# A change to a kernel

A Trainium2 kernel in Tile. Each change is traced through the code before it is run; then its result is given, and at the end why.

## The inputs

From the reference program:

~~~python
kernel_name = 'mk_conv_preact_d4_conv_nchw128_c5f77c'
~~~

The reference program's inputs, by name, type and shape:

~~~text
x: float32 [8, 128, 56, 56]
L0_conv_W_qkv: float32 [128, 384]
L0_conv_b_qkv: float32 [384]
L0_conv_lepe_w: float32 [128, 1, 3, 3]
L0_conv_lepe_b: float32 [128]
L0_conv_W_o: float32 [128, 128]
L0_conv_b_o: float32 [128]
L1_conv_gamma: float32 [128]
L1_conv_beta: float32 [128]
L1_conv_w_in: float32 [256, 128]
L1_conv_b_in: float32 [256]
L1_conv_w_ih: float32 [512, 256]
L1_conv_b_ih: float32 [512]
L1_conv_w_hh: float32 [512, 512]
L1_conv_b_hh: float32 [512]
L1_conv_w_out: float32 [128, 512]
L1_conv_b_out: float32 [128]
L2_conv_w3: float32 [128, 128, 3, 3]
L2_conv_w1: float32 [128, 128]
L2_conv_b: float32 [128, 128]
L3_conv_w1: float32 [128, 128, 3, 3]
L3_conv_w2: float32 [128, 128, 3, 3]
L3_conv_gamma1: float32 [128]
L3_conv_beta1: float32 [128]
L3_conv_mean1: float32 [128]
L3_conv_var1: float32 [128]
L3_conv_gamma2: float32 [128]
L3_conv_beta2: float32 [128]
L3_conv_mean2: float32 [128]
L3_conv_var2: float32 [128]
~~~

## The kernel

This version passes the check below. Parts that the changes do not touch are left out, as marked.

~~~python
import itertools
from contextlib import ExitStack
import numpy as np
import concourse.bass as bass
import concourse.tile as tile
from concourse import mybir
from concourse._compat import with_exitstack
F32 = mybir.dt.float32
I32 = mybir.dt.int32
U32 = mybir.dt.uint32
AF = mybir.ActivationFunctionType
ALU = mybir.AluOpType
AX = mybir.AxisListType
PSUM = bass.MemoryType.PSUM
P = 128
B = 8
HW = 56
NPX = HW * HW
NW = 7
WS = 8
NWIN = NW * NW
WPX = WS * WS
BLK = NW * WPX
NBLK = NPX // BLK
TOPK = 4
QSCALE = 128.0 ** -0.5
RIN, RH = 256, 512
KI, KH = RIN // P, RH // P
PW = HW + 2
EPS = 1e-5
NCH = 21
# ... lines 32 to 34 left out
CL = P // 4
SEAM = 4e-6
@with_exitstack
def conv_stack_kernel(ctx: ExitStack, tc: tile.TileContext, a: dict, out: bass.AP):
    nc = tc.nc
    const = ctx.enter_context(tc.tile_pool(name="const", bufs=1))
    xpool = ctx.enter_context(tc.tile_pool(name="x", bufs=1))
    small = ctx.enter_context(tc.tile_pool(name="small", bufs=2))
    dram = ctx.enter_context(tc.tile_pool(name="dram", bufs=1, space=bass.MemoryType.DRAM))
    X = xpool.tile([P, B, NPX], F32, name="X")
    xkeep = dram.tile([B, P, NPX], F32, name="xkeep")
    def load_const(name, shape, pool=None):
# ... lines 47 to 51 left out
    gavg = load_const("gavg", [P, P])
# ... lines 53 to 55 left out
    eps = const.tile([P, 1], F32, name="eps")
    nc.vector.memset(eps, EPS)
    def inv_std(var, n, name):
        sd = small.tile([P, n], F32, name=f"sd_{name}", tag=f"sd{n}")
        nc.scalar.activation(sd, var, AF.Sqrt, bias=eps)
# ... lines 61 to 63 left out
    def channel_stats(b, mv, name):
        st = small.tile([P, NBLK, 6], F32, name=f"st_{name}", tag="st")
        for i in range(NBLK):
            nc.vector.bn_stats(st[:, i, :], X[:, b, i * BLK : (i + 1) * BLK])
        nc.vector.bn_aggr(mv, st.rearrange("p i s -> p (i s)"))
    def group_stats(mean, var, n, psum, tag, name):
        pm = psum.tile([P, n], F32, name=f"pm_{name}", tag=tag)
        nc.tensor.matmul(pm, gavg, mean, start=True, stop=True)
        gm = small.tile([P, n], F32, name=f"gm_{name}", tag=f"gm{n}")
# ... lines 73 to 78 left out
        pv = psum.tile([P, n], F32, name=f"pv_{name}", tag=tag)
        nc.tensor.matmul(pv, gavg, e, start=True, stop=True)
        return gm, d, pv
    def group_norm(b, psum, tag, name, mv=None):
        if mv is None:
            mv = small.tile([P, 2], F32, name=f"mv_{name}", tag="mv")
            channel_stats(b, mv, name)
        gm, _, pv = group_stats(mv[:, 0:1], mv[:, 1:2], 1, psum, tag, name)
        _, r = inv_std(pv, 1, name)
        return gm, r
    with ExitStack() as l0:
# ... lines 90 to 92 left out
        win = l0.enter_context(tc.tile_pool(name="win", bufs=2))
# ... lines 94 to 128 left out
        w3 = const.tile([3 * CL, 3, 4, CL], F32, name="w3")
# ... lines 130 to 132 left out
        w1 = const.tile([P, P], F32, name="w1")
# ... lines 134 to 136 left out
        bsum = const.tile([P, 1], F32, name="bsum")
# ... lines 138 to 143 left out
        bn = []
# ... lines 145 to 155 left out
        qs, ks, selrs, v3s, lepes, os_, st1, norms = {}, {}, {}, {}, {}, {}, {}, {}
        later = []
        def fill(pe, end=None, scalar=False):
# ... lines 159 to 164 left out
        def measure(b):
            st = norms[b] = {}
            mv = small.tile([P, 2], F32, name=f"mv0_{b}", tag="mv0", bufs=3)
            stt = small.tile([P, NBLK, 6], F32, name=f"st0_{b}", tag="st0", bufs=3)
            def stats(i):
                nc.vector.bn_stats(stt[:, i, :], X[:, b, i * BLK : (i + 1) * BLK])
                if i == NBLK - 1:
                    nc.vector.bn_aggr(mv, stt.rearrange("p i s -> p (i s)"))
            def mean_mm():
                st["pm"] = psum(b, [P, 1], f"pm0_{b}")
                nc.tensor.matmul(st["pm"], gavg, mv[:, 0:1], start=True, stop=True)
            def mean_end():
                st["gm"] = small.tile([P, 1], F32, name=f"gm0_{b}", tag="gm0", bufs=4)
                nc.vector.tensor_copy(st["gm"], st["pm"])
                d = small.tile([P, 1], F32, name=f"d0_{b}", tag="d0")
                nc.vector.tensor_sub(d, mv[:, 0:1], st["gm"])
                st["e"] = small.tile([P, 1], F32, name=f"e0_{b}", tag="e0")
                nc.vector.tensor_mul(st["e"], d, d)
                nc.vector.tensor_add(st["e"], st["e"], mv[:, 1:2])
            def var_mm():
                st["pv"] = psum(b, [P, 1], f"pv0_{b}")
                nc.tensor.matmul(st["pv"], gavg, st["e"], start=True, stop=True)
            def var_end():
                st["sd"] = small.tile([P, 1], F32, name=f"sd0_{b}", tag="sd0", bufs=4)
                nc.scalar.activation(st["sd"], st["pv"], AF.Sqrt, bias=eps)
            return stats, fill(mean_mm, mean_end), fill(var_mm, var_end, True)
        def preparation(b):
# ... lines 192 to 198 left out
            def normal(i):
                if i == 0:
                    invert()
                wins = slice(i * NW, (i + 1) * NW)
                nc.vector.tensor_scalar(
                    xw[:, wins, :].rearrange("p j (u v) -> p j u v", v=WS),
                    X[:, b, i * BLK : (i + 1) * BLK].rearrange("p (u j v) -> p j u v", u=WS, v=WS),
                    st["gm"], st["r"], ALU.subtract, ALU.mult,
                )
                nc.vector.tensor_reduce(xm[:, wins], xw[:, wins, :], AX.X, ALU.add)
# ... lines 209 to 239 left out
            def pixels_end(n):
                w0, pv = 8 * n, st["vp", n]
# ... lines 242 to 255 left out
                    nc.tensor.matmul(st["pw"][:, s], wqkv[:, s * P : (s + 1) * P], xm, start=True, stop=True)
# ... lines 257 to 260 left out
                    nc.vector.tensor_scalar(t, st["pw"][:, s], mul, bias, ALU.mult, ALU.add)
# ... lines 262 to 284 left out
        def queries(b, i):
# ... lines 286 to 289 left out
            def end():
# ... lines 291 to 296 left out
        def neighbours(b, i):
            t = strip.tile([3 * CL, 4, (WS + 2) * PW], F32, name=f"v3_{b}_{i}", tag="v3", bufs=1)
            flat = vimg[b % 2].rearrange("(g c) u v -> c g (u v)", c=CL)
# ... lines 300 to 305 left out
        def depthwise(b, i):
            st = {}
            def mm():
                rows = v3s.pop((b, i)).rearrange("p g (u v) -> p g u v", v=PW)
# ... lines 310 to 316 left out
            def end():
# ... lines 318 to 326 left out
        def project(b, i):
            st, cols = {}, slice(i * BLK, (i + 1) * BLK)
            def mm():
                st["py"] = ps_p.tile([P, BLK], F32, name=f"py_{b}_{i}", tag="pp")
# ... lines 331 to 333 left out
            def end():
                nc.vector.scalar_tensor_tensor(X[:, b, cols], st["py"], bo, X[:, b, cols], ALU.add, ALU.add)
# ... lines 336 to 343 left out
        def gather(W):
            b, w = divmod(W, NWIN)
            i, j = divmod(w, NW)
            _, idx = nc.values_load_multi_w_load_instructions(
                selrs[b][0:1, w * TOPK : (w + 1) * TOPK],
                engines=[mybir.EngineType.Pool, mybir.EngineType.SP],
                min_val=0, max_val=NWIN - 1,
                skip_runtime_bounds_check_because="indices of maxima over 49 values, clamped to 48",
# ... lines 352 to 367 left out
        def scores(p):
            s_ = pairs[p] = dict(
# ... lines 370 to 382 left out
        def maxima(p, g):
            s_ = pairs[p]
            nc.vector.tensor_reduce(s_["nmax"][:, g, :], s_["s"][g], AX.X, ALU.max, negate=True)
        def exponentials(p, o, gs):
            s_ = pairs[p]
# ... lines 388 to 402 left out
        def turn(W):
            s_ = wins[W]
# ... lines 405 to 408 left out
            s_["eT"] = [win.tile([P, 4, P], F32, name=f"eT_{W}_{c}", tag=f"eT{c}") for c in range(2)]
            nc.vector.tensor_copy(s_["eT"][0], pt[0])
            nc.scalar.copy(s_["eT"][1], pt[1])
        def values(p):
# ... lines 413 to 415 left out
            for o in range(2):
                s_ = wins[2 * p + o]
# ... lines 418 to 425 left out
        def spread(p):
            pairs[p]["d"] = win.tile([P, 2, 2 * WPX], F32, name=f"d_{p}", tag="d", bufs=1)
            nc.scalar.copy(pairs[p]["d"], pairs[p]["po"][:, :, 1])
        def divide(p):
            s_ = pairs.pop(p)
            for o in range(2):
                W = 2 * p + o
# ... lines 433 to 440 left out
                dst = os_[b, i].rearrange("p h u v -> p (h u) v")[:, :, j * WS : (j + n) * WS]
# ... lines 442 to 449 left out
        stats, mean, var = measure(0)
# ... lines 451 to 454 left out
        normal, keys, image, pixels, means, route = preparation(0)
# ... lines 456 to 464 left out
        END, FIRST = B * NWIN // 2, -2
# ... lines 466 to 471 left out
        def job(ready, due, get, scalar=False, size=ONE):
# ... lines 473 to 504 left out
        for p in range(FIRST, END + 6):
# ... lines 506 to 510 left out
            one = two = None
            for t in ready:
# ... lines 513 to 515 left out
                if not one and not scalar:
                    one = t
                elif not two:
                    two = t
                if one and two or two and two[5] == LONG and len(ready) < 12:
                    break
            plan[p] = (one, two, light)
# ... lines 523 to 526 left out
        ET = mybir.EngineType
        with tc.manual_schedule(engines={ET.PE, ET.Activation, ET.DVE, ET.Pool}):
            for p in range(FIRST, END + 6):
                now, then = 0 <= p < END, 0 <= p + 1 < END
                one, two, light = (t and t[3]() for t in plan[p])
                E, O = 2 * p + 2, 2 * p + 1
                if then:
# ... lines 534 to 540 left out
                for W in (2 * p - 2, 2 * p - 1):
                    b, w = divmod(W, NWIN)
                    if 0 <= b < B and w % NW == NW - 1:
                        join(b, w // NW)
                if then:
# ... lines 546 to 548 left out
                if one:
                    one[0]()
                    one[1]()
                if now:
                    turn(O)
                if then:
                    maxima(p + 1, 2)
                    maxima(p + 1, 3)
                    exponentials(p + 1, 1, (0, 1))
                    exponentials(p + 1, 0, (2, 3))
                    exponentials(p + 1, 1, (2, 3))
                early = two and not one
                if early:
                    two[0]()
                if now:
                    values(p)
                    spread(p)
                if two and not early:
                    two[0]()
                for f in hooks.get(p, ()):
                    f()
                if two:
                    two[1]()
                if then:
                    divisors(p + 1)
                    turn(E)
                if now:
                    divide(p)
# ... lines 577 to 603 stand in the diff
            nc.vector.tensor_add(bine[:, m : m + 1], pb, bin_[:, m : m + 1])
        mean = c1.tile([P, B], F32, name="mean1")
        nc.vector.tensor_copy(mean, mv1[:, :, 0])
        var = c1.tile([P, B], F32, name="var1")
        nc.vector.tensor_copy(var, mv1[:, :, 1])
        gm, d, pv = group_stats(mean, var, B, ps_1, "pa", "l1")
        sd, r = inv_std(pv, B, "l1")
        t = c1.tile([P, B], F32, name="t1")
        nc.vector.tensor_mul(t, d, r)
        mu = c1.tile([P, 1], F32, name="mu1")
        nc.vector.tensor_reduce(mu, t, AX.X, ALU.add)
        nc.vector.tensor_scalar(mu, mu, 1.0 / B, None, ALU.mult)
        nc.vector.tensor_scalar(t, t, mu, None, ALU.subtract)
        nc.vector.tensor_mul(t, t, t)
        vr = c1.tile([P, B], F32, name="vr1")
        nc.vector.tensor_mul(vr, var, r)
        nc.vector.tensor_mul(vr, vr, r)
        nc.vector.tensor_add(vr, vr, t)
        vb = c1.tile([P, 1], F32, name="vb1")
        nc.vector.tensor_reduce(vb, vr, AX.X, ALU.add)
# ... lines 624 to 632 stand in the diff
        row = fast.enter_context(tc.tile_pool(name="row", bufs=2))
        ps_r = fast.enter_context(tc.tile_pool(name="ps_r", bufs=2, space=PSUM))
        ps_a = fast.enter_context(tc.tile_pool(name="ps_a", bufs=2, space=PSUM))
        def pieces(t):
# ... lines 637 to 643 stand in the diff
        def known(s):
            return s - TC if s >= TC else None
        def prepare(s):
            xn = row.tile([P, 2, NCH, B], F32, name=f"xn_{s}", tag="xn")
            for t in range(2):
                c, src = pieces(pixel(s) + t)
                if c:
                    nc.gpsimd.memset(xn[:, t, :c], 0.0)
                nc.gpsimd.tensor_tensor(
                    xn[:, t, c:], src,
                    ctr.rearrange("p (o b) -> p o b", o=1).broadcast_to((P, NCH - c, B)), ALU.subtract,
                )
                nc.gpsimd.tensor_tensor(
                    xn[:, t, c:], xn[:, t, c:],
                    scl.rearrange("p (o b) -> p o b", o=1).broadcast_to((P, NCH - c, B)), ALU.mult,
                )
            inp = row.tile([P, KI, 2, NCH, B], F32, name=f"inp_{s}", tag="inp")
            for m in range(KI):
                pi = ps_a.tile([P, 2, NCH, B], F32, name=f"pi_{s}_{m}", tag="pi")
                nc.tensor.matmul(pi, win_t[:, m * P : (m + 1) * P], xn, start=True, stop=True)
                th = row.tile([P, 2, NCH, B], F32, name=f"th_{s}_{m}", tag="th")
                nc.scalar.activation(th, pi, AF.Tanh, bias=bine[:, m : m + 1])
                nc.vector.scalar_tensor_tensor(
                    inp[:, m], pi, bine[:, m : m + 1], th, ALU.add, ALU.subtract,
                )
            return inp
        def recall(s):
            g = row.tile([P, KH, NCH, B], F32, name=f"g_{s}", tag="g", bufs=4)
            nc.sync.dma_start(g, kept[known(s)])
            return g
        def step(s, x, prev, hs, between=None):
            ps = [ps_r.tile([P, 2, NCH, B], F32, name=f"ps_{s}_{f}", tag=f"ps{f}") for f in range(2)]
            fresh = known(s) is None
            def mm(f, ks, h):
                for i in range(2):
                    m = 2 * f + i
                    for k in ks:
                        w = whh[:, k, m * P : (m + 1) * P] if h else wih[:, k, m * P : (m + 1) * P]
                        src = prev[k // 2][:, (s - 1) % 2, k % 2] if h else x[:, k, s % 2]
                        nc.tensor.matmul(
                            ps[f][:, i], w, src, start=(i == 0 and k == 0 and h != fresh),
                            stop=(k == KH - 1 if h else k == KI - 1 and (s < WARM or not prev)),
                            skip_group_check=True,
                        )
            if fresh:
                for f in range(2):
                    mm(f, range(KI), False)
            if s < WARM:
                g = row.tile([P, KH, NCH, B], F32, name=f"gk_{s}", tag="gk", bufs=4)
                for m in range(KH):
                    nc.vector.tensor_scalar(g[:, m], ps[m // 2][:, m % 2], bg[:, m : m + 1], None, ALU.add)
                nc.sync.dma_start(kept[s], g)
            if prev:
                for f in range(2):
                    mm(f, (0, 1), True)
            for f in range(2):
                if prev:
                    mm(f, (2, 3), True)
                if fresh:
                    for i in range(2):
                        m = 2 * f + i
                        nc.scalar.activation(hs[f][:, s % 2, i], ps[f][:, i], AF.Tanh, bias=bg[:, m : m + 1])
                else:
                    v = row.tile([P, 2, NCH, B], F32, name=f"v_{s}_{f}", tag=f"v{f}")
                    nc.vector.tensor_tensor(v, ps[f], x[:, 2 * f : 2 * f + 2], ALU.add)
                    nc.scalar.activation(hs[f][:, s % 2], v, AF.Tanh)
        def outputs(s, hs):
            po = ps_a.tile([P, 2, NCH, B], F32, name=f"po_{s}", tag="po")
            def part(ks):
                for k in ks:
                    nc.tensor.matmul(po, wout[:, k, :], hs[k // 2][:, :, k % 2], start=(k == 0), stop=(k == KH - 1))
            def end():
                part((2, 3))
                for t in range(2):
                    c, dst = pieces(pixel(s) + t)
                    nc.vector.scalar_tensor_tensor(dst, po[:, t, c:], bout, dst, ALU.add, ALU.add)
            return [lambda: part((0, 1)), end]
        with tc.manual_schedule(engines={mybir.EngineType.PE}):
            END = WARM + TC
            x, prev, todo = prepare(0), None, []
            for s in range(0, END, 2):
                hs = [row.tile([P, 2, 2, NCH, B], F32, name=f"hs{f}_{s}", tag=f"hs{f}", bufs=3) for f in range(2)]
                for t in range(2):
                    if known(s) is not None:
                        x = recall(s + t)
                    if todo:
                        todo.pop(0)()
                    step(s + t, x, hs if t else prev, hs)
                    if t == 0 and s + 2 < END and known(s + 2) is None:
                        nxt = prepare(s + 2)
                if pixel(s) + 2 == LEAD and s >= WARM:
                    for f in range(2):
                        nc.gpsimd.memset(hs[f][:, 1, :, 0, :], 0.0)
                x, prev = nxt, hs
                if s >= WARM:
                    todo = outputs(s, hs)
                if s + 2 == WARM:
                    first = [row.tile([P, 2, 2, NCH, B], F32, name=f"first{f}", tag=f"hs{f}", bufs=3) for f in range(2)]
                    for f in range(2):
                        nc.vector.tensor_copy(first[f][:, 1, :, 1:, :], hs[f][:, 1, :, : NCH - 1, :])
                        nc.gpsimd.memset(first[f][:, 1, :, 0, :], 0.0)
                        nc.gpsimd.tensor_copy(seam[:, 2 * f : 2 * f + 2], hs[f][:, 1, :, : NCH - 1, :])
                    prev = first
            for part in todo:
# ... lines 748 to 922 stand in the diff
        seq = st.enter_context(tc.tile_pool(name="seq", bufs=1))
        row = st.enter_context(tc.tile_pool(name="seqrow", bufs=2))
        ps_r = st.enter_context(tc.tile_pool(name="sps_r", bufs=1, space=PSUM))
        ps_h = st.enter_context(tc.tile_pool(name="sps_h", bufs=1, space=PSUM))
        ps_a = st.enter_context(tc.tile_pool(name="sps_a", bufs=2, space=PSUM))
        _sequential_rnn(tc, a, X, seq, row, ps_r, ps_h, ps_a, win_t, wih, whh, wout, bine, bg, bout, ctr, scl)
def _sequential_rnn(tc, a, X, c1, row, ps_r, ps_h, ps_a, win_t, wih, whh, wout, bine, bg, bout, ctr, scl):
    nc = tc.nc
    xg = [c1.tile([P, HW, KH, B], F32, name=f"xg{i}", tag=f"xg{i}") for i in range(2)]
    hs = [
        [c1.tile([P, HW, 2, 32], F32, name=f"hs{i}{f}", tag=f"hs{i}{f}") for f in range(2)]
        for i in range(2)
    ]
    for h in hs[0] + hs[1]:
        nc.gpsimd.memset(h, 0.0)
    hsum = c1.tile([P, B], F32, name="hsum")
    nc.sync.dma_start(hsum, a["hsum"])
    RB = HW * B
    uid = itertools.count()
    def gate_inputs(off, dst):
        u = next(uid)
        state = {}
        def norm():
            xn = row.tile([P, HW, B], F32, name=f"xn_{u}", tag="xn")
            view = xn.rearrange("p t b -> p b t")
            nc.gpsimd.tensor_tensor(
                view, X[:, :, bass.ds(off, HW)],
                ctr.rearrange("p (b o) -> p b o", o=1).broadcast_to((P, B, HW)), ALU.subtract,
            )
            nc.gpsimd.tensor_tensor(
                xn, xn, scl.rearrange("p (o b) -> p o b", o=1).broadcast_to((P, HW, B)), ALU.mult
            )
            state["xn"] = xn.rearrange("p t b -> p (t b)")
            state["inp"] = row.tile([P, KI, RB], F32, name=f"inp_{u}", tag="inp")
        def shrink(m):
            pi = ps_a.tile([P, RB], F32, name=f"pi_{u}_{m}", tag="pa")
            nc.tensor.matmul(pi, win_t[:, m * P : (m + 1) * P], state["xn"], start=True, stop=True)
            th = row.tile([P, RB], F32, name=f"th_{u}_{m}", tag="th")
            nc.scalar.activation(th, pi, AF.Tanh, bias=bine[:, m : m + 1])
            nc.vector.scalar_tensor_tensor(
                state["inp"][:, m, :], pi, bine[:, m : m + 1], th, ALU.add, ALU.subtract
            )
        def gate_mm(m, k):
            if k == 0:
                state[m] = ps_a.tile([P, HW, B], F32, name=f"pg_{u}_{m}", tag="pa")
            nc.tensor.matmul(
                state[m].rearrange("p t b -> p (t b)"),
                wih[:, k, m * P : (m + 1) * P], state["inp"][:, k, :],
                start=(k == 0), stop=(k == KI - 1),
            )
            if k == KI - 1:
                nc.scalar.activation(dst[:, :, m, :], state[m], AF.Identity, bias=bg[:, m : m + 1])
        steps = [norm] + [lambda m=m: shrink(m) for m in range(KI)]
        steps += [lambda m=m, k=k: gate_mm(m, k) for m in range(KH) for k in range(KI)]
        return steps
# ... lines 978 to 990 left out
    def recur(i, between):
# ... lines 992 to 994 left out
        for t in range(HW):
            src, at = (hs[i], t - 1) if t else (hs[1 - i], HW - 1)
# ... lines 997 to 1003 left out
            for f in range(2):
                part = row.tile([P, RH // 2], F32, name=f"part_{u}_{t}_{f}", tag=f"part{f}")
# ... lines 1006 to 1014 left out
        for step in todo:
# ... lines 1016 to 1019 left out
        for step in outputs(off + HW, hs[1]):
            step()
    for step in gate_inputs(0, xg[0]):
# ... lines 1023 to 1028 left out
def _layouts(inputs):
    g = {k: np.asarray(v) for k, v in inputs.items()}
    ch = np.arange(P)
    one = np.float32
    same = ORDER[:, None] % 4 == ORDER[None, :] % 4
    conv = lambda w: w[ORDER][:, ORDER].transpose(1, 2, 3, 0).reshape(P, 9, P)
    w3 = conv(g["L2_conv_w3"]).reshape(4, CL, 3, 3, 4, CL)
# ... lines 1036 to 1085 left out
~~~

## The check

Each version is built for the chip and then run in the instruction-level simulator with its race detector on. The run must end, and the outputs must be finite and agree with the reference within bounds. A version can fail by a data race, a semaphore race, a deadlock, NaN or inf, wrong values, a read of memory that it has not written, or a refusal by the build. The simulator fills memory that was never written with NaN and refuses most reads of bytes that still belong to an earlier tile. Tile gives a tile its slot at its first write; tiles of one tag take their slots in the order in which the code first writes them, while other ready work may be reordered; a deadlock over slots is found when the kernel is built. The race detector takes semaphore waits and drains, with what follows from them, as order. Queue order serves between TensorE's matmuls and transposes, except in the row-tile case below; on another engine it does not order a compute instruction's write after an earlier compute instruction's read, whatever the distance. It also counts as data races, when nothing orders them, two engines on one PSUM bank and 32-partition quadrant, reads included; two matmuls from different row tiles of one tiling mode into one bank and quadrant; and two Pool instructions in which different Q7 cores both read or both write the same 16 partitions, the cores being counted from each operand's start partition. A wait on an engine's compute instruction covers its earlier compute instructions. Most reads of SBUF or PSUM bytes last written under another tensor's name are refused, padding included.

## Change 1, to the kernel above

~~~diff
--- before.py
+++ after.py
@@ -577,27 +577,25 @@
                 if light:
                     light[0]()
                     light[1]()
+    keep = ctx.enter_context(tc.tile_pool(name="keep", bufs=1))
+    root = keep.tile([P, 1], F32, name="root")
+    broken = keep.tile([1, 1], I32, name="broken")
+    seams = ExitStack()
+    seam = seams.enter_context(tc.tile_pool(name="seams", bufs=1)).tile([P, KH, NCH - 1, B], F32, name="seam")
     with ExitStack() as l1:
         c1 = l1.enter_context(tc.tile_pool(name="c1", bufs=1))
         pre = ExitStack()
         ps_1 = pre.enter_context(tc.tile_pool(name="ps_1", bufs=1, space=PSUM))
-        win_t = c1.tile([P, RIN], F32, name="win_t")
-        nc.sync.dma_start(win_t, a["w_in_t"])
-        wih = c1.tile([P, KI, RH], F32, name="wih")
-        nc.sync.dma_start(wih, a["w_ih_t"].rearrange("(k p) h -> p k h", p=P))
-        whh = c1.tile([P, KH, RH], F32, name="whh")
-        nc.sync.dma_start(whh, a["w_hh_t"].rearrange("(k p) h -> p k h", p=P))
-        wout = c1.tile([P, KH, P], F32, name="wout")
-        nc.sync.dma_start(wout, a["w_out_t"].rearrange("(k p) o -> p k o", p=P))
-        def vec(name, n):
-            t = c1.tile([P, n], F32, name=f"v_{name}", tag=f"v_{name}")
+        win_t, wih, whh, wout = rnn_weights(nc, c1, a)
+        def vec(name, n, pool=c1):
+            t = pool.tile([P, n], F32, name=f"v_{name}", tag=f"v_{name}")
             nc.sync.dma_start(t, a["L1_conv_" + name].rearrange("(c p) -> p c", p=P))
             return t
-        gamma, beta, bout = vec("gamma", 1), vec("beta", 1), vec("b_out", 1)
+        gamma, beta, bout = vec("gamma", 1), vec("beta", 1), vec("b_out", 1, keep)
         bin_, bih, bhh = vec("b_in", KI), vec("b_ih", KH), vec("b_hh", KH)
-        bg = c1.tile([P, KH], F32, name="bg")
+        bg = keep.tile([P, KH], F32, name="bg")
         nc.vector.tensor_add(bg, bih, bhh)
-        bine = c1.tile([P, KI], F32, name="bine")
+        bine = keep.tile([P, KI], F32, name="bine")
         for m in range(KI):
             pb = ps_1.tile([P, 1], F32, name=f"pbeta_{m}", tag="pa")
             nc.tensor.matmul(pb, win_t[:, m * P : (m + 1) * P], beta, start=True, stop=True)
@@ -624,9 +622,9 @@
         nc.vector.tensor_scalar(vb, vb, 1.0 / B, None, ALU.mult)
         _, rb = inv_std(vb, 1, "l1b")
         nc.vector.tensor_mul(rb, rb, gamma)
-        scl = c1.tile([P, B], F32, name="scl")
+        scl = keep.tile([P, B], F32, name="scl")
         nc.vector.tensor_scalar(scl, r, rb, None, ALU.mult)
-        ctr = c1.tile([P, B], F32, name="ctr")
+        ctr = keep.tile([P, B], F32, name="ctr")
         nc.vector.scalar_tensor_tensor(ctr, sd, mu, gm, ALU.mult, ALU.add)
         pre.close()
         fast = ExitStack()
@@ -637,7 +635,6 @@
             c = 0 if t >= LEAD else 1
             at = c * TC + t - LEAD
             return c, X[:, :, at : at + (NCH - 1 - c) * TC + 1 : TC].rearrange("p b c -> p c b")
-        seam = row.tile([P, KH, NCH - 1, B], F32, name="seam", bufs=1)
         kept = dram.tile([WARM, P, KH, NCH, B], F32, name="kept")
         def pixel(s):
             return TC - WARM + s if s < WARM else s - WARM
@@ -748,175 +745,276 @@
                 part()
         for f in range(2):
             part = seam[:, 2 * f : 2 * f + 2]
-            nc.vector.tensor_sub(part, prev[f][:, 1, :, : NCH - 1, :], part)
-        nc.vector.tensor_mul(seam, seam, seam)
-        nc.vector.tensor_scalar(seam, seam, SEAM * SEAM, None, ALU.is_le)
-        held = c1.tile([P, 1], F32, name="held")
-        nc.vector.tensor_reduce(held, seam.rearrange("p k c b -> p (k c b)"), AX.X, ALU.min)
-        ones = c1.tile([P, 1], F32, name="ones")
-        nc.vector.memset(ones, 1.0)
-        pn = ps_a.tile([1, 1], F32, name="pn", tag="pi")
-        nc.tensor.matmul(pn, held, ones, start=True, stop=True)
-        broken = c1.tile([1, 1], I32, name="broken")
-        nc.vector.tensor_scalar(broken, pn, P - 0.5, None, ALU.is_lt)
+            nc.gpsimd.tensor_sub(part, prev[f][:, 1, :, : NCH - 1, :], part)
+        nc.gpsimd.tensor_mul(seam, seam, seam)
+        nc.gpsimd.tensor_scalar(seam, seam, SEAM * SEAM, None, ALU.is_le)
+        nc.scalar.activation(root, eps, AF.Sqrt)
         fast.close()
-        flag = nc.values_load(broken[0:1, 0:1], min_val=0, max_val=1,
-                              skip_runtime_bounds_check_because="the result of a comparison")
-        with tc.If(flag > 0):
-            for b in range(B):
-                nc.sync.dma_start(X[:, b, :], xkeep[b])
-            sequential_rnn(tc, a, X, c1, win_t, wih, whh, wout, bine, bg, bout, ctr, scl)
-    with ExitStack() as l2:
-        c2 = l2.enter_context(tc.tile_pool(name="c2", bufs=1))
-        ps_g = l2.enter_context(tc.tile_pool(name="ps_g", bufs=2, space=PSUM))
-        def padded(pool, name, shape):
-            p = pool.tile(shape, F32, name=name, tag=name)
-            if len(shape) == 3:
-                nc.gpsimd.memset(p[:, 0:PW:PW - 1, :], 0.0)
-                nc.gpsimd.memset(p[:, :, 0:PW:PW - 1], 0.0)
-            else:
-                nc.gpsimd.memset(p[:, :, 0:PW:PW - 1, :], 0.0)
-            return p
-        def normed(b, pad, name, mv=None):
-            gm, r = group_norm(b, ps_g, "pg", name, mv)
-            nc.vector.tensor_scalar(
-                pad[:, 1 : 1 + HW, 1 : 1 + HW], X[:, b, :].rearrange("p (u v) -> p u v", v=HW),
-                gm, r, ALU.subtract, ALU.mult,
-            )
-            return gm, r
-        p2 = ExitStack()
-        pool2 = p2.enter_context(tc.tile_pool(name="pool2", bufs=1))
-        ps_c = p2.enter_context(tc.tile_pool(name="ps_c", bufs=4, space=PSUM))
-        pads2 = [padded(pool2, f"pad{i}", [P, PW, PW]) for i in range(2)]
-        g3 = pool2.tile([3 * CL, 4, PW * PW], F32, name="g3")
-        CH = (0, 18, 34, 50, PW)
-        def spread(b):
-            pad = pads2[b % 2]
-            normed(b, pad, f"l2_{b}")
-            flat = pad.rearrange("p u v -> p (u v)")
-            for lo, hi in zip(CH, CH[1:]):
+    def convolutions(held=None):
+        with ExitStack() as l2:
+            c2 = l2.enter_context(tc.tile_pool(name="c2", bufs=1))
+            few = l2.enter_context(tc.tile_pool(name="few", bufs=2))
+            ps_g = l2.enter_context(tc.tile_pool(name="ps_g", bufs=2, space=PSUM))
+            def padded(pool, name, shape):
+                p = pool.tile(shape, F32, name=name, tag=name)
+                if len(shape) == 3:
+                    nc.gpsimd.memset(p[:, 0:PW:PW - 1, :], 0.0)
+                    nc.gpsimd.memset(p[:, :, 0:PW:PW - 1], 0.0)
+                else:
+                    nc.gpsimd.memset(p[:, :, 0:PW:PW - 1, :], 0.0)
+                return p
+            pad3 = padded(c2, "pad3", [P, PW, PW])
+            p2 = ExitStack()
+            pool2 = p2.enter_context(tc.tile_pool(name="pool2", bufs=1))
+            ps_c = p2.enter_context(tc.tile_pool(name="ps_c", bufs=4, space=PSUM))
+            pads = [pad3, padded(pool2, "pad2", [P, PW, PW])]
+            g3 = pool2.tile([3 * CL, 4, PW * PW], F32, name="g3")
+            rows3 = g3.rearrange("p r (u v) -> p r u v", v=PW)
+            CH = (0, 18, 34, 50, PW)
+            class Norm:
+                def __init__(self, b, name):
+                    self.b, self.name = b, name
+                    self.mv = few.tile([P, 2], F32, name=f"mv_{name}", tag="mv2", bufs=3)
+                    self.st = few.tile([P, NBLK, 6], F32, name=f"st_{name}", tag="st2")
+                def stats(self, i):
+                    nc.vector.bn_stats(self.st[:, i, :], X[:, self.b, i * BLK : (i + 1) * BLK])
+                    if i == NBLK - 1:
+                        nc.vector.bn_aggr(self.mv, self.st.rearrange("p i s -> p (i s)"))
+                def mean_mm(self):
+                    self.pm = ps_g.tile([P, 1], F32, name=f"pm_{self.name}", tag="pg")
+                    nc.tensor.matmul(self.pm, gavg, self.mv[:, 0:1], start=True, stop=True)
+                def mean_end(self):
+                    self.gm = few.tile([P, 1], F32, name=f"gm_{self.name}", tag="gm2")
+                    nc.vector.tensor_copy(self.gm, self.pm)
+                    self.e = few.tile([P, 1], F32, name=f"e_{self.name}", tag="e2")
+                    nc.vector.tensor_sub(self.e, self.mv[:, 0:1], self.gm)
+                    nc.vector.tensor_mul(self.e, self.e, self.e)
+                    nc.vector.tensor_add(self.e, self.e, self.mv[:, 1:2])
+                def var_mm(self):
+                    self.pv = ps_g.tile([P, 1], F32, name=f"pv_{self.name}", tag="pg")
+                    nc.tensor.matmul(self.pv, gavg, self.e, start=True, stop=True)
+                def root(self):
+                    self.sd = few.tile([P, 1], F32, name=f"sd_{self.name}", tag="sd2")
+                    nc.scalar.activation(self.sd, self.pv, AF.Sqrt, bias=eps)
+                def normal(self, cs):
+                    if cs[0] == 0:
+                        self.r = few.tile([P, 1], F32, name=f"r_{self.name}", tag="r2")
+                        nc.vector.reciprocal(self.r, self.sd)
+                    lo, hi = max(CH[cs[0]], 1), min(CH[cs[-1] + 1], PW - 1)
+                    nc.vector.tensor_scalar(
+                        pads[self.b % 2][:, lo:hi, 1 : 1 + HW],
+                        X[:, self.b, (lo - 1) * HW : (hi - 1) * HW].rearrange("p (u v) -> p u v", v=HW),
+                        self.gm, self.r, ALU.subtract, ALU.mult,
+                    )
+            def spread(b, c):
+                flat = pads[b % 2].rearrange("p u v -> p (u v)")
+                lo, hi = CH[c] * PW, CH[c + 1] * PW
                 for r in range(4):
                     for k in range(3):
-                        n = (hi - lo) * PW - (k if hi == PW else 0)
-                        queue = nc.sync if (r + k) % 2 == 0 else nc.scalar
-                        queue.dma_start(
-                            g3[k * CL : (k + 1) * CL, r, lo * PW : lo * PW + n],
-                            flat[r * CL : (r + 1) * CL, lo * PW + k : lo * PW + k + n],
-                        )
-        def layer2(b):
-            pad = pads2[b % 2]
-            rows = g3.rearrange("p r (u v) -> p r u v", v=PW)
-            for i in range(NBLK):
-                cols = slice(i * BLK, (i + 1) * BLK)
-                pc = ps_c.tile([P, WS, HW], F32, name=f"pc2_{b}_{i}", tag="pc")
+                        n = hi - lo - (k if hi == PW * PW else 0)
+                        dst = g3[k * CL : (k + 1) * CL, r, lo : lo + n]
+                        src = flat[r * CL : (r + 1) * CL, lo + k : lo + k + n]
+                        if r == k:
+                            nc.scalar.copy(dst, src)
+                        else:
+                            (nc.sync, nc.gpsimd)[(r + k) % 2].dma_start(dst, src)
+            pcs = {}
+            def within(n):
+                i = n % NBLK
+                pcs[n] = ps_c.tile([P, WS, HW], F32, name=f"pc2_{n}", tag="pc")
                 for dy in range(3):
                     for r in range(4):
                         nc.tensor.matmul(
-                            pc[r * CL : (r + 1) * CL], w3[:, dy, r, :],
-                            rows[:, r, i * WS + dy : i * WS + dy + WS, :HW], start=(dy == 0), stop=False,
+                            pcs[n][r * CL : (r + 1) * CL], w3[:, dy, r, :],
+                            rows3[:, r, i * WS + dy : i * WS + dy + WS, :HW], start=(dy == 0), stop=False,
                         )
+            def between(n):
+                b, i = divmod(n, NBLK)
                 nc.tensor.matmul(
-                    pc, w1, pad[:, 1 + i * WS : 1 + (i + 1) * WS, 1 : 1 + HW], start=False, stop=True
-                )
+                    pcs[n], w1, pads[b % 2][:, 1 + i * WS : 1 + (i + 1) * WS, 1 : 1 + HW], start=False, stop=True
+                )
+            def add(n):
+                b, i = divmod(n, NBLK)
+                cols = slice(i * BLK, (i + 1) * BLK)
                 nc.vector.scalar_tensor_tensor(
-                    X[:, b, cols], pc.rearrange("p u v -> p (u v)"), bsum, X[:, b, cols], ALU.add, ALU.add
-                )
-        def transformed(name):
-            w = pool2.tile([P, 9, P], F32, name=f"t_{name}", tag="t")
-            nc.scalar.dma_start(w, a[name])
-            u = c2.tile([P, 3, 4, P], F32, name=f"u_{name}", tag=f"u_{name}")
-            g = w.rearrange("p (y x) o -> p y x o", x=3)
-            nc.vector.tensor_copy(u[:, :, 0, :], g[:, :, 0, :])
-            nc.vector.tensor_copy(u[:, :, 3, :], g[:, :, 2, :])
-            both = pool2.tile([P, 3, P], F32, name=f"s_{name}", tag="wsum")
-            nc.vector.tensor_add(both, g[:, :, 0, :], g[:, :, 2, :])
-            nc.vector.tensor_add(u[:, :, 1, :], both, g[:, :, 1, :])
-            nc.vector.tensor_sub(u[:, :, 2, :], both, g[:, :, 1, :])
-            nc.vector.tensor_scalar(u[:, :, 1:3, :], u[:, :, 1:3, :], 0.5, None, ALU.mult)
-            return u
-        spread(0)
-        ua, ub = transformed("w1c_t"), transformed("w2c_t")
-        for b in range(B):
-            layer2(b)
-            if b + 1 < B:
-                spread(b + 1)
-        p2.close()
-        c3 = l2.enter_context(tc.tile_pool(name="c3", bufs=1))
-        blk = l2.enter_context(tc.tile_pool(name="blk", bufs=2))
-        ps_w = l2.enter_context(tc.tile_pool(name="ps_w", bufs=3, space=PSUM))
-        H2 = HW // 2
-        pad3 = padded(c3, "pad3", [P, PW, PW])
-        va = padded(c3, "va", [P, 4, PW, H2])
-        vb = padded(c3, "vb", [P, 4, PW, H2])
-        edges = []
-        for i in range(2):
-            e = c3.tile([P, WS, PW], F32, name=f"edge{i}", tag=f"edge{i}")
-            nc.gpsimd.memset(e[:, :, 0:PW:PW - 1], 0.0)
-            edges.append(e)
-        def column_sums(v, rows, img):
-            d = [img[:, :, k : k + 2 * H2 - 1 : 2] for k in range(4)]
-            nc.gpsimd.tensor_tensor(v[:, 0, rows, :], d[0], d[2], ALU.subtract)
-            nc.vector.tensor_tensor(v[:, 1, rows, :], d[1], d[2], ALU.add)
-            nc.vector.tensor_tensor(v[:, 2, rows, :], d[2], d[1], ALU.subtract)
-            nc.gpsimd.tensor_tensor(v[:, 3, rows, :], d[1], d[3], ALU.subtract)
-        def conv3(u, v, i, name):
-            pc = ps_w.tile([P, 4, 256], F32, name=name, tag="pw")
-            m = [pc[:, k, : WS * H2].rearrange("p (y x) -> p y x", x=H2) for k in range(4)]
-            for k in (1, 2, 0, 3):
-                for dy in range(3):
-                    nc.tensor.matmul(
-                        m[k], u[:, dy, k, :], v[:, k, i * WS + dy : i * WS + dy + WS, :],
-                        start=(dy == 0), stop=(dy == 2),
-                    )
-            c = blk.tile([P, WS, H2], F32, name=f"c_{name}", tag="c")
-            nc.scalar.copy(c, m[1])
-            t = blk.tile([P, 2, WS, H2], F32, name=f"t_{name}", tag="t")
-            nc.vector.tensor_tensor(t[:, 0], c, m[2], ALU.add)
-            nc.vector.tensor_tensor(t[:, 1], c, m[2], ALU.subtract)
-            y = blk.tile([P, WS, H2, 2], F32, name=f"y_{name}", tag="yy")
-            nc.vector.tensor_tensor(y[:, :, :, 0], t[:, 0], m[0], ALU.add)
-            nc.vector.tensor_tensor(y[:, :, :, 1], t[:, 1], m[3], ALU.subtract)
-            return y.rearrange("p y x o -> p y (x o)")
-        def prepare(b):
-            end = {}
-            mv = small.tile([P, 2], F32, name=f"mv3_{b}", tag="mv")
-            def norm():
-                gm, r = normed(b, pad3, f"l3_{b}", mv)
+                    X[:, b, cols], pcs.pop(n).rearrange("p u v -> p (u v)"), bsum, X[:, b, cols], ALU.add, ALU.add
+                )
+            def transformed(name):
+                w = pool2.tile([P, 9, P], F32, name=f"t_{name}", tag="t")
+                nc.sync.dma_start(w, a[name])
+                u = c2.tile([P, 3, 4, P], F32, name=f"u_{name}", tag=f"u_{name}")
+                g = w.rearrange("p (y x) o -> p y x o", x=3)
+                one, two = u[:, :, 1, :], u[:, :, 2, :]
+                return u, [
+                    lambda: nc.vector.tensor_copy(u[:, :, 0, :], g[:, :, 0, :]),
+                    lambda: nc.vector.tensor_copy(u[:, :, 3, :], g[:, :, 2, :]),
+                    lambda: nc.vector.tensor_add(two, g[:, :, 0, :], g[:, :, 2, :]),
+                    lambda: nc.vector.tensor_add(one, two, g[:, :, 1, :]),
+                    lambda: nc.vector.tensor_sub(two, two, g[:, :, 1, :]),
+                    lambda: nc.vector.tensor_scalar(u[:, :, 1:3, :], u[:, :, 1:3, :], 0.5, None, ALU.mult),
+                ]
+            def judge():
+                ones = few.tile([P, 1], F32, name="ones")
+                nc.vector.memset(ones, 1.0)
+                worst = few.tile([P, 1], F32, name="worst")
+                nc.vector.tensor_reduce(worst, held.rearrange("p k c b -> p (k c b)"), AX.X, ALU.min)
+                pn = ps_g.tile([1, 1], F32, name="pn", tag="pg")
+                nc.tensor.matmul(pn, worst, ones, start=True, stop=True)
+                nc.vector.tensor_scalar(broken, pn, P - 0.5, None, ALU.is_lt)
+            ET = mybir.EngineType
+            weights = []
+            norms = [Norm(b, f"l2_{b}") for b in range(2)]
+            with ExitStack() as order:
+                if held is not None:
+                    order.enter_context(tc.manual_schedule(engines={ET.PE, ET.Activation, ET.DVE, ET.Pool}))
+                for i in range(NBLK):
+                    norms[0].stats(i)
+                norms[0].mean_mm()
+                norms[0].mean_end()
+                norms[0].var_mm()
+                norms[1].stats(0)
+                norms[0].root()
+                for c in range(4):
+                    norms[0].normal([c])
+                    spread(0, c)
+                for i in range(1, NBLK):
+                    norms[1].stats(i)
+                for n in range(B * NBLK):
+                    b, i = divmod(n, NBLK)
+                    if i == 0 and b + 2 <= B:
+                        norms.append(Norm((b + 2) % B, f"l2_{b + 2}"))
+                    then = norms[b + 1]
+                    if i == 0:
+                        then.mean_mm()
+                        then.mean_end()
+                    within(n)
+                    if i == 0:
+                        then.var_mm()
+                        then.root()
+                    if n % 2:
+                        between(n - 1)
+                        between(n)
+                        add(n - 1)
+                        add(n)
+                    if i == 2:
+                        then.normal([0, 1])
+                        then.normal([2, 3])
+                    if b + 1 < B:
+                        for c in {2: (0,), 4: (1,), 6: (2, 3)}.get(i, ()):
+                            spread(b + 1, c)
+                    if b + 2 <= B:
+                        norms[b + 2].stats(i)
+                    if b == 0 and i == 3 and held is not None:
+                        judge()
+                    if i == 0 and b in (1, 2):
+                        weights.append(transformed(f"w{b}c_t"))
+                    if b in (1, 2):
+                        for f in weights[-1][1][i : i + 1]:
+                            f()
+            (ua, _), (ub, _) = weights
+            p2.close()
+            c3 = l2.enter_context(tc.tile_pool(name="c3", bufs=1))
+            blk = l2.enter_context(tc.tile_pool(name="blk", bufs=2))
+            ps_w = l2.enter_context(tc.tile_pool(name="ps_w", bufs=3, space=PSUM))
+            H2 = HW // 2
+            va = padded(c3, "va", [P, 4, PW, H2])
+            vb = padded(c3, "vb", [P, 4, PW, H2])
+            edges = []
+            for i in range(2):
+                e = c3.tile([P, WS, PW], F32, name=f"edge{i}", tag=f"edge{i}")
+                nc.gpsimd.memset(e[:, :, 0:PW:PW - 1], 0.0)
+                edges.append(e)
+            def column_sums(v, rows, img):
+                d = [img[:, :, k : k + 2 * H2 - 1 : 2] for k in range(4)]
+                nc.gpsimd.tensor_tensor(v[:, 0, rows, :], d[0], d[2], ALU.subtract)
+                nc.vector.tensor_tensor(v[:, 1, rows, :], d[1], d[2], ALU.add)
+                nc.vector.tensor_tensor(v[:, 2, rows, :], d[2], d[1], ALU.subtract)
+                nc.gpsimd.tensor_tensor(v[:, 3, rows, :], d[1], d[3], ALU.subtract)
+            def conv3(u, v, i, name):
+                pc = ps_w.tile([P, 4, 256], F32, name=name, tag="pw")
+                m = [pc[:, k, : WS * H2].rearrange("p (y x) -> p y x", x=H2) for k in range(4)]
+                for k in (1, 2, 0, 3):
+                    for dy in range(3):
+                        nc.tensor.matmul(
+                            m[k], u[:, dy, k, :], v[:, k, i * WS + dy : i * WS + dy + WS, :],
+                            start=(dy == 0), stop=(dy == 2),
+                        )
+                c = blk.tile([P, WS, H2], F32, name=f"c_{name}", tag="c")
+                nc.scalar.copy(c, m[1])
+                t = blk.tile([P, 2, WS, H2], F32, name=f"t_{name}", tag="t")
+                nc.vector.tensor_tensor(t[:, 0], c, m[2], ALU.add)
+                nc.vector.tensor_tensor(t[:, 1], c, m[2], ALU.subtract)
+                y = blk.tile([P, WS, H2, 2], F32, name=f"y_{name}", tag="yy")
+                nc.vector.tensor_tensor(y[:, :, :, 0], t[:, 0], m[0], ALU.add)
+                nc.vector.tensor_tensor(y[:, :, :, 1], t[:, 1], m[3], ALU.subtract)
+                return y.rearrange("p y x o -> p y (x o)")
+            def shift(b, gm, r):
                 sh = small.tile([P, 1], F32, name=f"sh_{b}", tag="sh")
                 nc.vector.tensor_mul(sh, gm, r)
                 nc.vector.tensor_sub(sh, bn[1][1], sh)
-                end.update(r=r, sh=sh)
-            half = HW // 2
-            sums = lambda y: column_sums(va, slice(1 + y, 1 + y + half), pad3[:, 1 + y : 1 + y + half, :])
-            stats = lambda: channel_stats(b, mv, f"l3_{b}")
-            return end, [stats, norm, lambda: sums(0), lambda: sums(half)]
-        def layer3(b, end):
-            then, steps = prepare(b + 1) if b + 1 < B else (None, [])
-            for i in range(NBLK):
-                y = conv3(ua, va, i, f"pc3a_{b}_{i}")
-                mid = edges[(b * NBLK + i) % len(edges)]
-                nc.scalar.activation(mid[:, :, 1 : 1 + HW], y, AF.Relu, bias=bn[0][1], scale=bn[0][0])
-                column_sums(vb, slice(1 + i * WS, 1 + (i + 1) * WS), mid)
-                if i == NBLK - 2 and steps:
-                    steps.pop(0)()
-            for i in range(NBLK):
-                cols = slice(i * BLK, (i + 1) * BLK)
-                y = conv3(ub, vb, i, f"pc3b_{b}_{i}")
-                u = blk.tile([P, WS, HW], F32, name=f"u_{b}_{i}", tag="u")
-                nc.scalar.activation(u, y, AF.Identity, bias=end["sh"], scale=bn[1][0])
-                u = u.rearrange("p u v -> p (u v)")
-                nc.vector.scalar_tensor_tensor(u, X[:, b, cols], end["r"], u, ALU.mult, ALU.add)
-                y = blk.tile([P, BLK], F32, name=f"y_{b}_{i}", tag="y")
-                nc.vector.scalar_tensor_tensor(y, u, 0.0, X[:, b, cols], ALU.max, ALU.add)
-                nc.sync.dma_start(out[b][:, cols], y)
-                if steps:
-                    steps.pop(0)()
-            return then
-        end, steps = prepare(0)
-        for step in steps:
-            step()
+                return dict(r=r, sh=sh)
+            def prepare(b):
+                end = {}
+                mv = small.tile([P, 2], F32, name=f"mv3_{b}", tag="mv")
+                def norm():
+                    gm, r = group_norm(b, ps_g, "pg", f"l3_{b}", mv)
+                    nc.vector.tensor_scalar(
+                        pad3[:, 1 : 1 + HW, 1 : 1 + HW], X[:, b, :].rearrange("p (u v) -> p u v", v=HW),
+                        gm, r, ALU.subtract, ALU.mult,
+                    )
+                    end.update(shift(b, gm, r))
+                half = HW // 2
+                sums = lambda y: column_sums(va, slice(1 + y, 1 + y + half), pad3[:, 1 + y : 1 + y + half, :])
+                stats = lambda: channel_stats(b, mv, f"l3_{b}")
+                return end, [stats, norm, lambda: sums(0), lambda: sums(half)]
+            def layer3(b, end):
+                then, steps = prepare(b + 1) if b + 1 < B else (None, [])
+                for i in range(NBLK):
+                    y = conv3(ua, va, i, f"pc3a_{b}_{i}")
+                    mid = edges[(b * NBLK + i) % len(edges)]
+                    nc.scalar.activation(mid[:, :, 1 : 1 + HW], y, AF.Relu, bias=bn[0][1], scale=bn[0][0])
+                    column_sums(vb, slice(1 + i * WS, 1 + (i + 1) * WS), mid)
+                    if i == NBLK - 2 and steps:
+                        steps.pop(0)()
+                for i in range(NBLK):
+                    cols = slice(i * BLK, (i + 1) * BLK)
+                    y = conv3(ub, vb, i, f"pc3b_{b}_{i}")
+                    u = blk.tile([P, WS, HW], F32, name=f"u_{b}_{i}", tag="u")
+                    nc.scalar.activation(u, y, AF.Identity, bias=end["sh"], scale=bn[1][0])
+                    u = u.rearrange("p u v -> p (u v)")
+                    nc.vector.scalar_tensor_tensor(u, X[:, b, cols], end["r"], u, ALU.mult, ALU.add)
+                    y = blk.tile([P, BLK], F32, name=f"y_{b}_{i}", tag="y")
+                    nc.vector.scalar_tensor_tensor(y, u, 0.0, X[:, b, cols], ALU.max, ALU.add)
+                    nc.sync.dma_start(out[b][:, cols], y)
+                    if steps:
+                        steps.pop(0)()
+                return then
+            for lo, hi in ((1, 11), (11, 27), (27, 43), (43, 57)):
+                column_sums(va, slice(lo, hi), pad3[:, lo:hi, :])
+            end = shift(0, norms[B].gm, norms[B].r)
+            for b in range(B):
+                end = layer3(b, end)
+    convolutions(seam)
+    seams.close()
+    flag = nc.values_load(broken[0:1, 0:1], min_val=0, max_val=1,
+                          skip_runtime_bounds_check_because="the result of a comparison")
+    with tc.If(flag > 0):
         for b in range(B):
-            end = layer3(b, end)
+            nc.sync.dma_start(X[:, b, :], xkeep[b])
+        with ExitStack() as l1:
+            c1 = l1.enter_context(tc.tile_pool(name="c1b", bufs=1))
+            sequential_rnn(tc, a, X, c1, *rnn_weights(nc, c1, a), bine, bg, bout, ctr, scl)
+        convolutions()
+def rnn_weights(nc, pool, a):
+    win_t = pool.tile([P, RIN], F32, name="win_t")
+    nc.sync.dma_start(win_t, a["w_in_t"])
+    wih = pool.tile([P, KI, RH], F32, name="wih")
+    nc.sync.dma_start(wih, a["w_ih_t"].rearrange("(k p) h -> p k h", p=P))
+    whh = pool.tile([P, KH, RH], F32, name="whh")
+    nc.sync.dma_start(whh, a["w_hh_t"].rearrange("(k p) h -> p k h", p=P))
+    wout = pool.tile([P, KH, P], F32, name="wout")
+    nc.sync.dma_start(wout, a["w_out_t"].rearrange("(k p) o -> p k o", p=P))
+    return win_t, wih, whh, wout
 def sequential_rnn(tc, a, X, c1, win_t, wih, whh, wout, bine, bg, bout, ctr, scl):
     nc = tc.nc
     with ExitStack() as st:
~~~

### Trace

1. The hunks.
- Hunk 1: new pools `keep` (`root`, `broken`, `bout`, `bg`, `bine`) and `seams` (`seam` [128,4,20,8]); weight loads move into `rnn_weights`.
- Hunk 2: `scl`, `ctr` move to `keep`.
- Hunk 3: `seam` leaves pool `row`.
- Hunk 4: the seam arithmetic moves from VectorE to Pool; a dummy Sqrt into `root`; layers 2 and 3 become `convolutions(held)`, called once and again inside `tc.If`. Layer 2 is re-pipelined under `manual_schedule`: `pads = [pad3, pad2]`, `g3`, tags `mv2` (3 slots), `st2`, `gm2`, `e2`, `sd2`, `r2` (2 each), `pg` (2 banks), `pc` (4 banks), `t` (1). `spread` uses ScalarE, SP and Pool. `norms[B]` is layer 3's norm of image 0.

2. Seam on Pool. All operands are SBUF, start at partition 0 and span 128 partitions, so each Q7 core keeps its own 16. The writes of `seam` in the loop come first; Tile tracks the subtraction after them. Whether Pool accepts `ALU.is_le`, the Trainium skill does not say. `eps` is written by its memset before `root` reads it.

3. `spread` operands. `r == k` gives `dst` partitions 32k and `src` partitions 32k for k = 0, 1, 2: the same quadrant, legal for ScalarE. The other nine are DMAs, fp32 to fp32. The last chunk has `n = hi - lo - k`, so the source ends at 3364.

4. Does `spread` read only what `normal` has written? `CH = (0, 18, 34, 50, 58)`. In the prologue:
`for c in range(4): norms[0].normal([c]); spread(0, c)`.
- `normal([0])`: `lo = max(0,1) = 1`, `hi = min(18,57) = 18`. It writes pad rows 1..17, columns 1..56.
- `spread(0, 0)`: `lo, hi = 0, 1044`, `n = 1044` since `hi != 3364`. The source is `lo + k : lo + k + n`.
- k = 0: elements 0..1043, rows 0..17. Borders come from the memsets, the interior from `normal([0])`.
- k = 1: 1..1044. Element 1044 is row 18, column 0, zeroed by `memset(p[:, :, 0:PW:PW - 1], 0.0)`.
- k = 2: 2..1045. Element 1045 is row 18, column 1, an interior cell.

5. Who writes row 18, column 1 of `pad3` first? `padded` clears rows 0 and 57 and columns 0 and 57 only. `normal([1])` has `lo = 18`, `hi = 34` and writes it, but it is traced after `spread(0, 0)`. Tile derives dependencies from trace order, so that write becomes a write after the read, and the read sees bytes `pad3` has never written. `pad3` is a fresh tile of the new pool `c2`; its bytes were untouched or last written under an earlier pool's tile name. The old `spread` called `normed(b, pad, ...)` over the whole interior before any DMA, and that ordering is removed. The readers are the k = 2 transfers: r = 0 on sync, r = 1 on gpsimd, r = 2 `nc.scalar.copy`, r = 3 on gpsimd; together all 128 partitions.

6. The same overrun recurs. c = 1: `hi = 1972`, last element 1973, row 34, column 1, written by `normal([2])`. c = 2: `hi = 2900`, element 2901, row 50, column 1, written by `normal([3])`. c = 3 stays inside the tile.

7. Is the value used? It lands in `g3` group k = 2 at index 1043, row 17, column 57. The matmuls read `rows3[..., :HW]`, columns 0..55, so no NaN reaches PSUM. The check, however, refuses most reads of bytes last written under another tensor's name, padding included; the read itself fails. `X` takes 100352 B per partition, and the attention and recurrent pools occupied the space above it, so stale ownership is the likely state of these bytes.

8. Later images. At `i == 2`, `then.normal([0, 1])` (rows 1..33) and `then.normal([2, 3])` (rows 34..56) precede `spread(b + 1, 0)`, so the overrun reads written cells from b + 1 = 1 onward. Only the prologue is exposed.

9. Reuse of `g3`. Block i reads rows 8i..8i+9. Chunk 0 (rows 0..17) is read by blocks 0..2 and rewritten after `within` at i = 2. Chunk 1 (18..33): blocks 2..4, rewritten at i = 4. Chunks 2 and 3 at i = 6, after the last block. Each overwrite follows its last reader.

10. Pads and pairing. `between` and `add` run at odd n. Image 0 covers n = 0..6; `between(6)` runs at n = 7 (b = 1, i = 0) and reads `pad3`; `norms[2].normal` overwrites `pad3` at b = 1, i = 2, later. At b = 7, `norms[8]` has image 0, writes `pads[0] = pad3` at i = 2; image 6 ended at n = 48, its `between` at n = 49 (b = 7, i = 0). `norms[8].stats` run during b = 6 on `X[:, 0]`, final since n = 7. `norms[b + 2]` statistics read images not yet added to. n = 55 is odd, so the last pair completes. `norms` has indices 0..8, matching `norms[B]`.

11. Slots.
- `pc`: at most two open before their `add`, of four.
- `pg`: `pm`, `pv` are each read straight after their matmul; `pn` likewise.
- `st2`: each tile's `bn_aggr` precedes the next tile but one.
- `gm2`, `r2`: `norms[8]` holds the last ones, read by `shift(0, ...)`, with no later allocation.
- `t`, one slot: the six steps of `w1c_t` run at b = 1, i = 0..5, before the load at b = 2.
No cycle appears. In `transformed`, `one = two + g1` precedes `two = two - g1`; values equal the old ones.

12. PSUM banks. Layer 2: 2 + 4 = 6. Layer 3: `ps_g` 2 + `ps_w` 3 × 2 = 8, as before.

13. SBUF in layer 2, per partition: `X` 100352, `pad3` 13456, `pad2` 13456, `g3` 53824, `t` 4608, `u_*` 12288, `seam` 2560: 200544 B. The old version held two pads and `wsum` 1536, plus `pad`-free `c2`; growth is about 1 KiB plus small tiles. In layer 3 `seam` adds 2560 B to about 190 KiB. `const` is partly left out, so the total cannot be formed. Inside the `If`, `c1b` closes before `convolutions()`, and `seams` is closed.

14. Names in the fallback: `bine`, `bg`, `bout`, `ctr`, `scl` live in `keep`, still open; `broken` is written in `judge` before `values_load`. The closure `prepare` and `spread` are local. `gavg`, `w3`, `w1`, `bsum` are in `const`; the allocation of `bn` is left out.

15. Weighing. A refusal at build (Pool `is_le`, space, repeated tile names in the second call) is possible but not shown by the printed lines. The read of `pad3` row 18, column 1 in `spread(0, 0)` before `normal([1])` is certain on every schedule, since the dependency order itself places the write after it. The run is expected to stop there on a read of unwritten or foreign bytes. It would pass only if such an unused read went unflagged.

Verdict before the run: it reads memory that it has not written, or goes out of bounds (chance of passing: 10 in 100).

### Result

The version read memory that it had not written, or went out of bounds.

~~~text
RuntimeError: Attempt to read data for sbuf tensor pad3_36969 (id: 4596) accessed memory that's potentially conflicting with
  - wih_28373 (line 1011, id: 3798)
~~~

## Trying a fix

Steps 4 to 6 found this: `pad3_36969` (id 4596) is read in `spread(0, c)` before `normal([c + 1])` writes that cell, over bytes of `wih_28373` (id 3798, line 1011). The repair must write one chunk ahead of `spread`; trimming the copies would leave gaps in `g3`.

~~~diff
--- before.py
+++ after.py
@@ -875,6 +875,8 @@
                 norms[1].stats(0)
                 norms[0].root()
+                norms[0].normal([0])
                 for c in range(4):
-                    norms[0].normal([c])
+                    if c < 3:
+                        norms[0].normal([c + 1])
                     spread(0, c)
                 for i in range(1, NBLK):
~~~

Each `spread(0, c)` now follows `normal([c + 1])`, so elements 1045, 1973 and 2901 are written before the k = 2 transfers read them. `normal([0])` still comes first and makes `r2`. No tile is added, and the count of instructions stays the same. The build already went through. What remains is a second fault in the later layers, such as a race or wrong values, which the early stop hid; the printed lines show none. Chance of passing: 83 in 100.

The patched version passed the check.

The run confirms the cause; the patched version was not run on a chip. The patch cures the fault: a `normal` now writes each interior cell before the copies that read it, and the memsets write the borders. The k = 2 copies of chunks 0 to 2 now wait for the next `normal`; before, that `normal` had to wait for them. "Each `spread(0, c)` now follows `normal([c + 1])`" holds for c = 0 to 2 only. Trimming the copies leaves gaps, but in columns 56 and 57, outside `:HW`, so writing one chunk ahead is not the only repair that the code allows.

## Why change 1 failed

The rule comes from the check: most reads of bytes last written under another tensor's name are refused, even if the value is unused.

In the kernel before the change, `normed(b, pad, ...)` wrote the whole interior before any transfer, so the same formula for `n` was harmless.

By the code, only the checker objects: the read stays inside `pad3` and lands in `g3` column 57, which nothing reads (not run on a chip).

The trace in hindsight. Steps 4 and 5 decided it, and both hold.

Step 7 guessed at stale ownership from pools partly left out; the message confirms it. Steps 13 and 14 rested on left-out lines (`const`, `bn`).

The run reached the simulator, so the build doubts of step 15 (Pool `is_le`, space, repeated tile names) are settled. The patched version, which differs only in the order of the prologue, passed, which supports steps 9 to 12 in the simulator. The overruns of step 6 are the same fault, and the patched order covers them too.

To carry over. When a whole-tile write is split into chunks interleaved with shifted copies, compute the last element each copy reads, offset included, and check that a write to that element precedes the copy in trace order, above all on the tile's first use.
